# Layer norm, windowed rotary attention, and routed plus shared experts

A Trainium2 kernel in raw Bass, and a series of changes to it. Each change is traced through the code, then its result is given.

The kernel handles 4 batches of 512 tokens as 16 tiles of 128, with one program per engine: `tensor`, `scalar`, `vector`, `gpsimd` and `sync`. Order between engines comes from the named semaphores in `SEMAPHORES`, which also order steps within one engine where its queue order is not enough. Each normalised tile is transposed and projected by PE into `proj_bank(T)`; the scalar engine copies out the queries and keys, the vector engine the values, and the Pool engine applies the rotary step. Queries and keys are split into bf16 parts in `qtok` and `ktok`, transposed by PE (the queries through `bank[4]`), and used for scores, exponentials and weighted values. Tokens are then scattered by expert into blocks of 128 rows, run through the routed experts, and joined with the shared expert and the attention output.

## The inputs

The reference program's inputs, by name, type and shape:

~~~text
L0_attn_x: float32 [4, 512, 256]
L0_attn_Wq: float32 [256, 256]
L0_attn_Wk: float32 [256, 16]
L0_attn_Wv: float32 [256, 16]
L0_attn_Wo: float32 [256, 256]
L0_attn_bo: float32 [256]
L0_ffn_router_w: float32 [256, 64]
L0_ffn_router_bias: float32 [64]
L0_ffn_wg: float32 [64, 256, 64]
L0_ffn_wu: float32 [64, 256, 64]
L0_ffn_wd: float32 [64, 64, 256]
L0_ffn_swg: float32 [2, 256, 256]
L0_ffn_swu: float32 [2, 256, 256]
L0_ffn_swd: float32 [2, 256, 256]
~~~

## The kernel

This version passes the check below. Parts that the changes do not touch are left out, as marked.

~~~python
import itertools
from contextlib import ExitStack
import numpy as np
import concourse.bass as bass
from concourse import mybir
B, L, D = 4, 512, 256
H, HD = 16, 16
ROT = HD // 4
WINDOW = 64
ROPE_BASE = 10000.0
MASKED = -1.0e9
E, F, TOPK = 64, 64, 4
S, HS = 2, 256
P = 128
NT = B * L // P
TPB = L // P
NC = D // P
QB = P // WINDOW
NBLK = NT * TOPK + E - 1
NQK = (H + 1) * HD
NPROJ = NQK + HD + E
FC = S * HS // P
QPARTS = (0, 0, 0, 1, 1, 2)
KPARTS = (0, 1, 2, 0, 1, 0)
SROWS = len(QPARTS) * HD
MROWS = 2
GT = 2
WE = 2 * NC * F
EPS = 1e-5
def layout_constants():
    pos = np.arange(L, dtype=np.float32)
    inv = np.exp(-np.log(np.float32(ROPE_BASE)) * (np.arange(0, 2 * ROT, 2).astype(np.float32) / np.float32(2 * ROT))).astype(np.float32)
    theta = (pos[:, None] * inv[None, :]).astype(np.float32)
    part = np.arange(P)
    rows = lambda a: np.ascontiguousarray(a.reshape(TPB, P, ROT).transpose(1, 0, 2).reshape(P, TPB * ROT))
    f32 = {
# ... lines 37 to 39 left out
        "ends": np.tile(P * np.arange(E), (P, 1)),
        "row": P * part[:, None],
        "half": (part // F)[:, None],
    }
    q, j = part % WINDOW, np.arange(P)
    band = (j[None, :] > q[:, None]) & (j[None, :] <= q[:, None] + WINDOW)
    first = band & (j[None, :] >= WINDOW)
    top = (part < WINDOW)[:, None]
    cost = lambda ok: np.where(ok, 0.0, MASKED)
    b16 = {
        "identb": np.eye(P),
        "mask": cost(band),
        "mask_first": cost(first),
        "maskT": np.where(top, cost(band), 0.0),
        "maskT_first": np.where(top, cost(first), 0.0),
        "spread": np.tile(np.where(top, np.eye(P)[:, :WINDOW], 0.0), (1, H // 2)),
        "before": (part[:, None] < part[None, :]),
        "ones": np.ones((P, P)),
        "ramp": np.tile(np.arange(P), (P, 1)),
    }
    pack = lambda d: ({n: a.shape[1] for n, a in d.items()}, np.concatenate([np.asarray(a, np.float32) for a in d.values()], 1))
    w32, a32 = pack(f32)
    w16, a16 = pack(b16)
    return (w32, a32), (w16, (a16.view(np.uint32) >> 16).astype(np.uint16))
SEMAPHORES = (
    "x0 x1 x2 x3 c32 router wproj c16 bias scattered wsh wshd wo v1_0 v1_1 v1_2 v1_3 placed0 placed1 bo aT_stored0 aT_stored1 "
    "w0 w1 w2 w3 w4 w5 w6 w7 wdn aT_back0 aT_back1 aT_back2 aT_back3 acc0 acc1 acc2 acc3 xrow0 xrow1 xrow2 xrow3 xrow4 xrow5 xrow6 xrow7 y0 y1 y2 y3 y4 y5 out "
    "x_T logits proj q_T k_T by_query max_T by_key weighted o_T a_T shared projected g_T up down "
    "totals ranked expert_row "
    "root xT_out logit proj_qk expo q_part q_out exp o_out aT th gT_out silu y_out "
    "stats moments var scaled rs normed proj_v biased route member totals_read rank_read slots "
    "q_left_late diag wslice shifted gate k_out max mpart max_out rden a_tok ah hs h y_out_dve based sum "
    "v_fill fill prep roped k_split q_left weights begun "
).split() + [f"fetched{T}" for T in range(NT - 1)] + [f"last_fetched{k}" for k in range(TOPK)]
def columns(t, widths):
    r, o = {}, 0
    for n, w in widths.items():
        r[n] = t[:, o:o + w]
        o += w
    return r
class Region:
    def __init__(self, t):
        self.t, self.o = t, 0
    def take(self, n, dt=mybir.dt.float32):
        wide = dt in (mybir.dt.float32, mybir.dt.int32, mybir.dt.uint32)
        words = n if wide else n // 2
        v = self.t[:, self.o:self.o + words]
        self.o += words
        assert self.o <= self.t.shape[1], (self.o, self.t.shape)
        return v if dt == mybir.dt.float32 else v.bitcast(dt)
def build(nc, x, Wq, Wk, Wv, Wo, bo, router_w, router_bias, wg, wu, wd, swg, swu, swd, c32, c16, w32, w16, out):
    f32, bf16, f16 = mybir.dt.float32, mybir.dt.bfloat16, mybir.dt.float16
    i32, u32 = mybir.dt.int32, mybir.dt.uint32
    ALU, ACT, AX = mybir.AluOpType, mybir.ActivationFunctionType, mybir.AxisListType
    ctx = ExitStack()
    s = {n: ctx.enter_context(nc.semaphore("s_" + n)) for n in SEMAPHORES}
    def sb(name, shape, dt=f32):
        return ctx.enter_context(nc.sbuf_tensor(name, shape, dt))
    psum = ctx.enter_context(nc.psum_tensor("bank", [P, 8 * 512], f32))
    bank = [psum[:, i * 512:(i + 1) * 512] for i in range(8)]
    cf, cb = sb("cf", [P, c32.shape[1]]), sb("cb", [P, c16.shape[1]], bf16)
    xnT = sb("xnT", [P, NC, NT * P])
    wall = sb("wall", [P, E * WE])
    wdn = sb("wdn", [P, E // 2 * D])
    xall = sb("xall", [P, NT * TOPK * D])
    spare = sb("spare", [P, 4864])
    bias_sb = sb("bias_sb", [P, E])
    pos_f = sb("pos_f", [P, NT, TOPK])
    slot_i, y_row = sb("slot_i", [P, NT, TOPK], i32), sb("y_row", [P, NT, TOPK], i32)
    gate = sb("gate", [P, NT, TOPK])
    wslice = sb("wslice", [1, 3, P], i32)
    halfmask = sb("halfmask", [P, P])
    small = sb("small", [P, 1152])
    aT_d = nc.dram_tensor("aT_d", (NT, P, D), f32, kind="Internal").ap()
    xs_d = nc.dram_tensor("xs_d", (NT * P * TOPK, D), f32, kind="Internal").ap()
    y_d = nc.dram_tensor("y_d", (NBLK * P, D), f32, kind="Internal").ap()
    k32, k16 = columns(cf, w32), columns(cb, w16)
    ident, identb = k32["ident"], k16["identb"]
    sm = Region(small)
    stats = sm.take(TPB * 6).rearrange("p (t s) -> p t s", s=6)
    mv = sm.take(NT * 2).rearrange("p (t s) -> p t s", s=2)
    var, rstd, newt = sm.take(NT), sm.take(NT), sm.take(NT)
    top8 = sm.take(NT * 8).rearrange("p (t k) -> p t k", k=8)
    arg8 = sm.take(NT * 8, u32).rearrange("p (t k) -> p t k", k=8)
    pick = sm.take(TOPK * NT, bf16).rearrange("p (k t) -> p k t", k=TOPK)
    total, ends, starts, cmp = sm.take(E), sm.take(E), sm.take(2 * E), sm.take(E)
    starts = starts.rearrange("p (i e) -> p i e", i=2)
    blk_expert, unread = sm.take(1), sm.take(1)
    esum, emax = sm.take(NT), sm.take(NT)
    brow = sm.take(2 * P)
    diag, onesf = brow[:, 0:P], brow[:, P:2 * P]
    EG = 8
    GW = EG * WE
    x_b = x.rearrange("b (t p) d -> b p t d", p=P)
    xio = Region(wall[:, 6 * GW:])
    x_in = [xio.take(TPB * D).rearrange("p (t d) -> p t d", d=D) for _ in range(B)]
    early = Region(spare)
    x_n = [early.take(TPB * D).rearrange("p (t d) -> p t d", d=D) for _ in range(B)]
# ... lines 138 to 146 left out
    SCORES_AT = ar.o // D
    NQ = 3
    qS = ar.take(NQ * H * P, bf16).rearrange("p (a w h q) -> p a w h q", a=NQ, w=QB, h=H)
    kS = ar.take(2 * (WINDOW + L), bf16).rearrange("p (a n) -> p a n", a=2)
    v0 = ar.take(NT * 32).rearrange("p (t d) -> p t d", d=32)
    v1 = ar.take(NT * 32).rearrange("p (t d) -> p t d", d=32)
    probs = [ar.take(H * WINDOW) for _ in range(2)]
# ... lines 154 to 159 left out
    rt = Region(wdn)
    logit = rt.take(NT * E).rearrange("p (t e) -> p t e", e=E)
    biased = rt.take(NT * E).rearrange("p (t e) -> p t e", e=E)
    onehot = rt.take(TOPK * NT * E, bf16).rearrange("p (k t e) -> p k t e", k=TOPK, e=E)
    member = rt.take(NT * E, bf16).rearrange("p (t e) -> p t e", e=E)
    product = rt.take(NT * E).rearrange("p (t e) -> p t e", e=E)
    expo = biased
    NX, NB, NY, NW = 8, 3, 6, 4
    rg = Region(spare)
# ... lines 169 to 175 left out
    XB = NT * TOPK
# ... lines 177 to 179 left out
    GN = GT * P
# ... lines 181 to 186 left out
    LATE_AT = af.o // D + E - 1
# ... lines 188 to 195 left out
    PER_T = QB * 2
    LOADS = {"wproj": 3 * 16, "wsh": 2 * S * 16, "wo": 4 * 16, "w": 2 * NC * 16, "wdn": E // EG * 16}
    XT = lambda T: (T + 1) * PER_T
    last_fill = 1 + 2
    def shared_units():
        for g in range(NT // GT + 1):
            for k in range(FC):
                if g < NT // GT:
                    yield "hidden", g * FC + k
                if g and k % 2:
                    yield "project", (g - 1) * GT + k // 2
    FIRST = 4
    FIRST_STEPS, ROUTE = 5, ((2, 0, 1, 1, 1), (3, 2, 2, 1, 1), (2, 1, 1, 1, 1))
    route_at = lambda T: ROUTE[T] if T < len(ROUTE) else (1, 0, 1, 0, 0)
    MEMBERS_AT, SLOTS_AT = 10, 22
    NORM = ((0,), (1,), (2, 3))
    LEFT_LATE = 5
    def left(T, part):
        if T < LEFT_LATE:
            return s["q_left"], 2 * T + part + 1
        return s["q_left_late"], 2 * (T - LEFT_LATE) + part + 1
    PROJECT = 6
    proj_bank = lambda T: bank[(4, 5, 6, 7, 5)[T] if T < 5 else 7]
    on_dve = lambda i: i < XB and i % 3 == 2
    N_Y_ACT = sum(not on_dve(i) for i in range(NBLK))
    def y_copied(i):
        done = sum(on_dve(j) == on_dve(i) for j in range(i + 1))
        return (s["y_out_dve"] if on_dve(i) else s["y_out"]), done
    y_bank = lambda i: bank[5 + i % 2][:, 0:D]
    def tensor(pe):
        small_reader, wide_reader = [], []
        def wide_free():
            for sem, n in wide_reader[-1]:
                pe.wait_ge(sem, n)
        def small_free():
            if small_reader:
                sem, n = small_reader[-1]
                pe.wait_ge(sem, n)
        def transpose_x(T):
            b, t = divmod(T, TPB)
            if T == 0:
                pe.wait_ge(s["c32"], 16)
            pe.wait_ge(s["normed"], T + 1)
            if T >= 2:
                pe.wait_ge(s["xT_out"], T - 1)
            pe.transpose(bank[T % 2][:, 0:P], x_n[b][:, t, 0::NC], ident)
            pe.transpose(bank[T % 2][:, P:2 * P], x_n[b][:, t, 1::NC], ident).then_inc(s["x_T"], 1)
        def logits(T):
            if T == 0:
                pe.wait_ge(s["router"], 16)
            pe.wait_ge(s["xT_out"], T + 1)
            for c in range(NC):
                ins = pe.matmul(bank[2 + T // 8][:, T % 8 * E:(T % 8 + 1) * E], xnT[:, c, T * P:(T + 1) * P],
                                wproj[:, c, NQK + HD:], start=c == 0, stop=c == NC - 1)
            ins.then_inc(s["logits"], 1)
        def project(T):
            if T == 0:
                pe.wait_ge(s["wproj"], LOADS["wproj"])
            if T == 4:
                pe.wait_ge(s["proj_qk"], 2)
                pe.wait_ge(s["proj_v"], 2)
            if T == 5:
                pe.wait_ge(s["proj_qk"], 4)
                pe.wait_ge(s["proj_v"], 4)
            if T > 5:
                wide_free()
            for c in range(NC):
                ins = pe.matmul(proj_bank(T)[:, 0:NQK + HD], xnT[:, c, T * P:(T + 1) * P], wproj[:, c, 0:NQK + HD],
                                start=c == 0, stop=c == NC - 1)
            ins.then_inc(s["proj"], 1)
            if T >= 5:
                wide_reader.append(((s["proj_qk"], T + 1), (s["proj_v"], T + 1)))
        def stack(T, i):
            if T == 0 and i == 0:
                pe.wait_ge(s["c16"], 16)
            if i == 0:
                pe.wait_ge(s["q_part"], 3 * T + 3)
            if T or i:
                pe.wait_ge(s["q_out"], 2 * T + i)
            o = bank[4][:, :].bitcast(bf16).rearrange("p (h n) -> p h n", n=P)
            for h in range(8):
                ins = pe.transpose(o[0:SROWS, h, :], qtok[T % 2][:, 8 * i + h, :, :].rearrange("p c d -> p (c d)"), identb)
            ins.then_inc(s["q_T"], 1)
        def stack_k(T):
            pe.wait_ge(s["k_split"], T // TPB + 1)
            small_free()
            pe.transpose(small16[0:SROWS + MROWS, 0:P], ktok[:, T, :], identb).then_inc(s["k_T"], 1)
            small_reader.append((s["k_out"], T + 1))
        def maxima(T, w):
            b, t = divmod(T, TPB)
            at = t * P + w * WINDOW
            if w == 0:
                pe.wait_ge(s["k_out"], T + 1)
                pe.wait_ge(s["q_out"], 2 * T + 2)
            n = PER_T * T + 2 * w
            if n:
# ... lines 292 to 302 left out
        def place(T):
            pe.wait_ge(s["mpart"], 2 * T + 2)
            small_free()
            pe.transpose(small16[0:MROWS * H, 0:P], negmax[T % 2].rearrange("p m n -> p (m n)"),
                         identb).then_inc(s["max_T"], 1)
            small_reader.append((s["max_out"], T + 1))
        def scores(T, w):
# ... lines 310 to 314 left out
            if T == 0 and w == 0:
                pe.wait_ge(s["biased"], 2)
                pe.wait_ge(s["logit"], 2)
            for e in range(2):
                n = PER_T * T + 2 * w + e
                if n >= 2:
                    pe.wait_ge(s["exp"], n - 1)
                pe.matmul(bank[2 + e][:, :], m, k16["spread"], start=True, stop=False)
                pe.matmul(bank[2 + e][:, :].rearrange("p (g q) -> p g q", g=8), kS[0:SROWS + MROWS, b % 2, at:at + P],
                          qS[0:SROWS + MROWS, T % NQ, w, 8 * e:8 * e + 8, :], start=False,
                          stop=True).then_inc(s["by_key"], 1)
        def weigh(T, w):
            n = QB * T + w
            pe.wait_ge(s["exp"], 2 * n + 2)
            if w == 1:
                v = v0[:, T, :]
            else:
# ... lines 332 to 334 left out
                if T:
                    pe.wait_ge(s["o_out"], T)
                else:
                    pe.wait_ge(s["rank_read"], 2)
# ... lines 339 to 342 left out
        def tokens(T):
            pe.wait_ge(s["o_out"], T + 1)
            small_free()
            for g in range(4):
                ins = pe.transpose(small_bank[:, g * P:(g + 1) * P], oT[:, g, :], ident)
            ins.then_inc(s["o_T"], 1)
            small_reader.append((s["a_tok"], T + 1))
        def attention(T):
            pe.wait_ge(s["a_tok"], T + 1)
            for c in range(NC):
                ins = pe.transpose(small_bank[:, c * P:(c + 1) * P], a_tok[:, c * P:(c + 1) * P], ident)
            ins.then_inc(s["a_T"], 1)
            small_reader.append((s["aT"], T + 1))
        def rank(i):
            ranks = bank[7 - 2 * i][:, :].rearrange("p (t e) -> p t e", e=E)
            pe.matmul(ranks, k16["before"], member[:, 8 * i:8 * i + 8, :], start=True, stop=False, skip_group_check=True)
            for t in range(7):
                ins = pe.matmul(ranks[:, t + 1:, :], k16["ones"],
                                member[:, 8 * i + t, :].unsqueeze(1).to_broadcast([P, 7 - t, E]),
                                start=False, stop=t == 6, skip_group_check=True)
            ins.then_inc(s["ranked"], 1)
        def routing():
            for _ in range(MEMBERS_AT):
                yield
            pe.wait_ge(s["member"], 1)
            small_free()
            for i in range(2):
                for t in range(8):
                    ins = pe.matmul(small_bank[:, i * E:(i + 1) * E], k16["ones"], member[:, 8 * i + t, :],
                                    start=t == 0, stop=t == 7)
            ins.then_inc(s["totals"], 1)
            small_reader.append((s["totals_read"], 1))
            wide_free()
            pe.wait_ge(s["proj_v"], 5)
            for i in range(2):
                rank(i)
            wide_reader.append(((s["rank_read"], 1),))
            for _ in range(SLOTS_AT - MEMBERS_AT - 1):
                yield
            yield
            wide_free()
            pe.wait_ge(s["diag"], 1)
            pe.matmul(bank[7][:, 0:P], onesf, diag, start=True, stop=True).then_inc(s["expert_row"], 1)
            wide_reader.append(((s["wslice"], 1),))
            yield
        def shared():
            banks = [bank[i] for i in (0, 4, 7, 1, 2)]
            reader = [None] * len(banks)
            for n, (kind, i) in enumerate(shared_units()):
# ... lines 392 to 406 left out
                else:
# ... lines 408 to 413 left out
                    for c in range(NC):
                        pe.matmul(o[:, 0:D], aT[:, T, c, :], wo_sb[:, c, :], start=c == 0, stop=False)
                    pe.wait_ge(s["hs"], (T // GT + 1) * FC)
                    for k in range(FC):
# ... lines 418 to 421 left out
        def turn(b):
            pe.wait_ge(s[f"xrow{b % NX}"], (b // NX + 1) * 16)
            if b >= 2:
                pe.wait_ge(s["gT_out"], b - 1)
            elif b == 0:
                pe.wait_ge(s["max"], XT(NT - 1))
# ... lines 428 to 432 left out
        def find_block(i):
            if i == 0:
                pe.wait_ge(s["wslice"], 1)
            if i % 4 == 0 and i < NBLK:
                pe.load(block_reg[i // 4 % 2], wslice[0:1, 2, i:i + 4])
        def up(i):
            if i == 0:
                pe.wait_ge(s["exp"], XT(NT - 1))
            pe.wait_ge(s["gT_out"], min(i, XB - 1) + 1)
            if i >= NB:
                pe.wait_ge(s["h"], i - NB + 1)
# ... lines 444 to 450 left out
        def find_down(i):
            if i % 4 == 0 and i < NBLK:
                pe.load(down_reg[i // 4 % 2], wslice[0:1, 1, i:i + 4])
        def down(i):
            if i == 0:
                pe.wait_ge(s["aT"], NT)
                pe.wait_ge(s["o_out"], NT)
                pe.wait_ge(s["wdn"], LOADS["wdn"])
            pe.wait_ge(s["h"], i + 1)
            if i >= 2:
                sem, n = y_copied(i - 2)
                pe.wait_ge(sem, n)
            o = pe.snap(down_reg[i // 4 % 2][i % 4], min_val=0, max_val=(E // 2 - 1) * D)
            pe.matmul(y_bank(i), hT[i % NB], wdn[:, bass.ds(o, D)], start=True, stop=True).then_inc(s["down"], 1)
        for T in range(NT):
            transpose_x(T)
            if T >= 1:
                logits(T - 1)
            if T == 2:
                project(0)
            if T == 8:
                project(1)
        logits(NT - 1)
        for T in range(2, PROJECT):
            project(T)
            if T == 3:
                pe.wait_ge(s["proj_qk"], 1)
                pe.wait_ge(s["proj_v"], 1)
                stack(0, 0)
        stack(0, 1)
        stack_k(0)
        stack_k(1)
        route = routing()
        for _ in range(FIRST_STEPS):
            next(route)
        for T in range(NT + 2):
            steps = route_at(T)
            last = 0 < T <= NT
            if T < NT:
                maxima(T, 0)
            if T + 1 < NT:
                stack(T + 1, 0)
            if T > 1:
                tokens(T - 2)
            if last:
                scores(T - 1, 0)
            for _ in range(steps[0]):
                next(route, None)
            if T < NT:
                maxima(T, 1)
            if T > 1:
                attention(T - 2)
            if T + 1 < NT:
                stack(T + 1, 1)
            if last:
# ... lines 506 to 527 left out
        for i in range(NBLK + 4):
# ... lines 529 to 536 left out
            find_block(i + 1)
        pe.wait_ge(s["q_out"], 2 * NT)
        shared()
    def scalar(act):
        act.dma_start(cf[:, :], c32).then_inc(s["c32"], 16)
        act.dma_start(wproj[:, :, NQK + HD:], rows(router_w)).then_inc(s["router"], 16)
        def root(n):
            ts = slice(NORM[n][0] * TPB, (NORM[n][-1] + 1) * TPB)
            act.wait_ge(s["var"], n + 1)
            act.activation(newt[:, ts], var[:, ts], ACT.Sqrt).then_inc(s["root"], 1)
        def copy_xT(T):
            act.wait_ge(s["x_T"], T + 1)
            act.activation(xnT[:, :, T * P:(T + 1) * P], bank[T % 2][:, 0:D].rearrange("p (c n) -> p c n", c=NC),
                           ACT.Copy).then_inc(s["xT_out"], 1)
        def copy_qk(T):
            act.wait_ge(s["proj"], T + 1)
            act.activation(qk[:, T].rearrange("p h d -> p (h d)"), proj_bank(T)[:, 0:NQK], ACT.Copy).then_inc(s["proj_qk"], 1)
        def copy_logits(i):
            act.wait_ge(s["biased"], i + 1)
            act.activation(logit[:, 8 * i:8 * i + 8, :], bank[2 + i][:, :].rearrange("p (t e) -> p t e", e=E),
                           ACT.Copy).then_inc(s["logit"], 1)
        def cast(T, part):
            q, qt = qk[:, T, 0:H, :], qtok[T % 2]
            n, first = QPARTS.count(part), QPARTS.index(part)
            if part == 0:
                if T >= 2:
                    act.wait_ge(s["q_T"], 2 * (T - 2) + 2)
                act.wait_ge(s["roped"], T + 1)
            else:
                act.wait_ge(*left(T, part - 1))
            source = q if part == 0 else rest[part - 1]
            act.activation(qt[:, :, first:first + n, :], source.unsqueeze(2).to_broadcast([P, H, n, HD]),
                           ACT.Copy).then_inc(s["q_part"], 1)
        def stack(T, i):
            act.wait_ge(s["q_T"], 2 * T + i + 1)
            if T >= NQ and i == 0:
                act.wait_ge(s["by_key"], XT(T - NQ))
            o = bank[4][:, :].bitcast(bf16).rearrange("p (h n) -> p h n", n=P)
            act.activation(qS[0:SROWS, T % NQ, :, 8 * i:8 * i + 8, :],
                           o[0:SROWS].rearrange("p h (w q) -> p w h q", w=QB), ACT.Copy).then_inc(s["q_out"], 1)
        def scores(T, w):
            n = QB * T + w
            for e in range(2):
                if n >= 2 and e == 0:
                    act.wait_ge(s["weighted"], n - 1)
                act.wait_ge(s["by_key"], 2 * n + e + 1)
                act.activation(probs[n % 2][:, e * 512:(e + 1) * 512], bank[2 + e][:, :], ACT.Exp).then_inc(s["exp"], 1)
        def output(T):
            act.wait_ge(s["weighted"], QB * T + 2)
            if T:
                act.wait_ge(s["o_T"], T)
            act.activation(oT.rearrange("p g (w q) -> p w g q", w=QB),
                           bank[5][:, :].rearrange("p (w g q) -> p w g q", w=QB, g=4), ACT.Copy).then_inc(s["o_out"], 1)
        def attention(T):
            act.wait_ge(s["a_T"], T + 1)
            if T >= 2:
                act.wait_ge(s[f"aT_stored{T % 2}"], T // 2 * 16)
            act.activation(aTb[T % 2], small_bank[:, 0:D].rearrange("p (c n) -> p c n", c=NC), ACT.Copy).then_inc(s["aT"], 1)
        def routing():
            for _ in range(SLOTS_AT + 2):
                yield
            act.wait_ge(s["shifted"], 1)
            act.activation(expo, expo, ACT.Exp).then_inc(s["expo"], 1)
            yield
        def shared():
            banks = [bank[i] for i in (0, 4, 7, 1, 2)]
            for n, (kind, i) in enumerate(shared_units()):
                if kind == "hidden":
                    act.wait_ge(s["shared"], i + 1)
                    if i >= 2:
                        act.wait_ge(s["ah"], i - 1)
                    act.activation(th[i % 2], banks[n % len(banks)][:, 0:GN], ACT.Tanh, scale=0.5).then_inc(s["th"], 1)
        def turn(b):
            if b == 0:
                act.wait_ge(s["q_left_late"], 2 * (NT - LEFT_LATE))
                act.wait_ge(s["q_part"], 3 * NT)
                act.wait_ge(s["k_T"], NT)
            elif b == SCORES_AT:
# ... lines 615 to 617 left out
            act.wait_ge(s["g_T"], b + 1)
            act.activation(xall[:, b * D:(b + 1) * D], bank[7 * (b % 2)][:, 0:D], ACT.Copy).then_inc(s["gT_out"], 1)
        def silu(i):
            act.wait_ge(s["up"], i + 1)
            if i >= NB:
                act.wait_ge(s["h"], i - NB + 1)
            act.activation(sg[i % NB][0:F], bank[1 + i % NB][0:F, 0:P], ACT.Silu).then_inc(s["silu"], 1)
        def copy_y(i):
            if on_dve(i):
                return
            act.wait_ge(s["down"], i + 1)
            if i >= NY:
                act.wait_ge(s[f"y{i % NY}"], i // NY * 16)
            act.activation(yb[i % NY], y_bank(i), ACT.Copy).then_inc(s["y_out"], 1)
        act.wait_ge(s["v_fill"], 3)
        act.activation(unread, v0[:, 0, 0:1], ACT.Sqrt)
        root(0)
        for T in range(NT):
            copy_xT(T)
            if T == 1:
                root(1)
            if T == 5:
                root(2)
            if T == 3:
                copy_qk(0)
            if T == 9:
                copy_qk(1)
            if T == 11:
                cast(0, 0)
        act.activation(unread, var[:, 0:1], ACT.Exp)
        copy_qk(2)
        copy_qk(3)
        cast(0, 1)
        cast(0, 2)
        cast(1, 0)
        copy_qk(4)
        stack(0, 0)
        cast(1, 1)
        copy_qk(5)
        stack(0, 1)
        cast(1, 2)
        for i in range(2):
            copy_logits(i)
        route = routing()
        for _ in range(FIRST_STEPS):
            next(route)
        for T in range(NT + 2):
            last = 0 < T <= NT
            if T + 1 < NT:
                stack(T + 1, 0)
            if T + 2 < NT:
                cast(T + 2, 0)
            if last:
                scores(T - 1, 0)
            if T > 1:
                attention(T - 2)
            if T + 2 < NT:
                cast(T + 2, 1)
            if T + 1 < NT:
                stack(T + 1, 1)
            if last:
                scores(T - 1, 1)
            if T + 2 < NT:
                cast(T + 2, 2)
            if last:
                output(T - 1)
# ... lines 684 to 692 left out
        for i in range(NBLK + 4):
# ... lines 694 to 697 left out
            if 1 <= i <= NBLK:
                silu(i - 1)
        shared()
    def vector(dve):
        rs_n = [0]
        def rs(ins):
            rs_n[0] += 1
            ins.then_inc(s["rs"], 1)
            dve.wait_ge(s["rs"], rs_n[0])
        def moments(b):
            dve.wait_ge(s[f"x{b}"], 16)
            for t in range(TPB):
                dve.bn_stats(stats[:, t, :], x_in[b][:, t, :]).then_inc(s["stats"], 1)
            for t in range(TPB):
                dve.wait_ge(s["stats"], b * TPB + t + 1)
                dve.bn_aggr(mv[:, b * TPB + t, :], stats[:, t, :]).then_inc(s["moments"], 1)
        def variance(n):
            ts = slice(NORM[n][0] * TPB, (NORM[n][-1] + 1) * TPB)
            dve.wait_ge(s["moments"], ts.stop)
            dve.tensor_scalar(var[:, ts], mv[:, ts, 1], EPS, None, ALU.add).then_inc(s["var"], 1)
        def scale(n):
            ts = slice(NORM[n][0] * TPB, (NORM[n][-1] + 1) * TPB)
            dve.wait_ge(s["root"], n + 1)
            rs(dve.reciprocal(rstd[:, ts], newt[:, ts]))
            rs(dve.tensor_tensor(newt[:, ts], rstd[:, ts], rstd[:, ts], ALU.mult))
            rs(dve.tensor_tensor(newt[:, ts], newt[:, ts], var[:, ts], ALU.mult))
            rs(dve.tensor_scalar(newt[:, ts], newt[:, ts], -0.5, 1.5, ALU.mult, ALU.add))
            dve.tensor_tensor(rstd[:, ts], rstd[:, ts], newt[:, ts], ALU.mult).then_inc(s["scaled"], 1)
        def normalize(b, n):
            dve.wait_ge(s["scaled"], n + 1)
            for t in range(TPB):
                T = b * TPB + t
                dve.tensor_scalar(x_n[b][:, t, :], x_in[b][:, t, :], mv[:, T, 0:1], rstd[:, T:T + 1],
                                  ALU.subtract, ALU.mult).then_inc(s["normed"], 1)
        def copy_v(T):
            dve.wait_ge(s["proj_qk"], T + 1)
            dve.tensor_copy(v0[:, T, 0:HD], proj_bank(T)[:, NQK:NQK + HD]).then_inc(s["proj_v"], 1)
        def stack(T):
            b, t = divmod(T, TPB)
            dve.wait_ge(s["k_T"], T + 1)
            if t == 0 and b >= 2:
                dve.wait_ge(s["by_key"], XT((b - 1) * TPB - 1))
            dve.tensor_copy(kS[0:SROWS + MROWS, b % 2, WINDOW + t * P:WINDOW + (t + 1) * P],
                            small16[0:SROWS + MROWS, 0:P]).then_inc(s["k_out"], 1)
        def leave(T, part):
            q, qt = qk[:, T, 0:H, :], qtok[T % 2]
            dve.wait_ge(s["q_part"], 3 * T + part + 1)
            if part:
                dve.wait_ge(s["q_left_late"], 2 * (T - LEFT_LATE) + 1)
            dve.tensor_tensor(rest[part], q if part == 0 else rest[0], qt[:, :, QPARTS.index(part), :],
                              ALU.subtract).then_inc(s["q_left_late"], 1)
        def maxima(T, w):
            for e in range(2):
                dve.wait_ge(s["by_query"], PER_T * T + 2 * w + e + 1)
                dve.tensor_reduce(maxf[T % 2][:, w * 8 + 4 * e:w * 8 + 4 * e + 4],
                                  bank[e][:, :].rearrange("p (g n) -> p g n", g=4), AX.X, ALU.max,
                                  negate=True).then_inc(s["max"], 1)
        def split(T):
            m, f = negmax[T % 2], maxf[T % 2]
            dve.wait_ge(s["max"], XT(T))
            if T >= 2:
                dve.wait_ge(s["max_T"], T - 1)
            dve.tensor_copy(m[:, 0, :], f).then_inc(s["mpart"], 1)
            dve.wait_ge(s["mpart"], 2 * T + 1)
            dve.tensor_tensor(m[:, 1, :], f, m[:, 0, :], ALU.subtract).then_inc(s["mpart"], 1)
        def place(T):
            dve.wait_ge(s["max_T"], T + 1)
            if T >= 2:
                dve.wait_ge(s[f"placed{T % 2}"], T // 2 * MROWS * 16)
            dve.tensor_copy(negmaxT[T % 2][0:MROWS * H, :], small16[0:MROWS * H, 0:P]).then_inc(s["max_out"], 1)
# ... lines 768 to 777 left out
        def chain(ins):
            route_n[0] += 1
            ins.then_inc(s["route"], 1)
            dve.wait_ge(s["route"], route_n[0])
        over_tiles = lambda v: v.unsqueeze(1).to_broadcast([P, NT, E])
        over_k = lambda v: v.unsqueeze(2).to_broadcast([P, NT, TOPK])
        def routing():
# ... lines 785 to 856 left out
            yield
            dve.wait_ge(s["logit"], 2)
            chain(dve.tensor_reduce(emax, logit, AX.X, ALU.max))
            dve.tensor_tensor(expo, logit, emax.unsqueeze(2).to_broadcast([P, NT, E]),
                              ALU.subtract).then_inc(s["shifted"], 1)
            yield
            yield
            dve.wait_ge(s["expo"], 1)
            chain(dve.tensor_reduce(esum, expo, AX.X, ALU.add))
            chain(dve.reciprocal(esum, esum))
# ... lines 867 to 876 left out
        def hidden(i):
            u = bank[1 + i % NB][F:P, 0:P]
            dve.wait_ge(s["silu"], i + 1)
            if i >= NB:
                dve.wait_ge(s["down"], i - NB + 1)
            for half in (slice(0, F), slice(F, P)):
                ins = dve.scalar_tensor_tensor(hT[i % NB][half], u, halfmask[half, i:i + 1], sg[i % NB][0:F],
                                               ALU.mult, ALU.mult)
            ins.then_inc(s["h"], 1)
        def copy_y(i):
            if not on_dve(i):
                return
            dve.wait_ge(s["down"], i + 1)
            if i >= NY:
                dve.wait_ge(s[f"y{i % NY}"], i // NY * 16)
            dve.tensor_copy(yb[i % NY], y_bank(i)).then_inc(s["y_out_dve"], 1)
        def shared():
            banks = [bank[i] for i in (0, 4, 7, 1, 2)]
            for n, (kind, i) in enumerate(shared_units()):
                o = banks[n % len(banks)]
                if kind == "hidden":
                    g, k = divmod(i, FC)
                    dve.wait_ge(s["th"], i + 1)
                    if i >= 2:
                        dve.wait_ge(s["hs"], i - 1)
                    dve.scalar_tensor_tensor(ah[i % 2], th[i % 2], 1.0, o[:, 0:GN], ALU.add, ALU.mult).then_inc(s["ah"], 1)
                    dve.wait_ge(s["ah"], i + 1)
                    if k == 0 and g >= 2:
# ... lines 905 to 907 left out
                else:
                    T = i
# ... lines 910 to 954 left out
        for T in range(NT + 2):
# ... lines 956 to 972 left out
            if late:
                leave(T + 2, 1)
            if T < NT:
                place(T)
# ... lines 977 to 989 left out
    def gpsimd(pool):
        pool.memset(v0[:, :, :], 1.0).then_inc(s["v_fill"], 1)
        pool.memset(v1[:, :, :], 1.0).then_inc(s["v_fill"], 1)
        pool.wait_ge(s["v_fill"], 2)
# ... lines 994 to 999 left out
        def prep(ins):
            prep_n[0] += 1
            ins.then_inc(s["prep"], 1)
            pool.wait_ge(s["prep"], prep_n[0])
        def prepare_k(b):
            ts = slice(b * TPB, (b + 1) * TPB)
            pool.wait_ge(s["proj_qk"], (b + 1) * TPB)
            k = qk[:, ts, H, :]
            x1, x2 = k[:, :, 0:ROT], k[:, :, ROT:2 * ROT]
            cs = k32["cos"].rearrange("p (t d) -> p t d", d=ROT)
            sn = k32["sin"].rearrange("p (t d) -> p t d", d=ROT)
            pool.tensor_tensor(krope[0], x1, cs, ALU.mult)
            pool.tensor_tensor(krope[1], x2, sn, ALU.mult)
            pool.tensor_tensor(krope[2], x1, sn, ALU.mult)
            prep(pool.tensor_tensor(krope[3], x2, cs, ALU.mult))
            pool.tensor_tensor(x1, krope[0], krope[1], ALU.subtract)
            prep(pool.tensor_tensor(x2, krope[2], krope[3], ALU.add))
            prep(pool.tensor_scalar(k, k, HD ** -0.5, None, ALU.mult))
            parts = ktok[:, ts, 0:SROWS].rearrange("p t (i d) -> p t i d", d=HD)
            twice = lambda v: v.unsqueeze(2).to_broadcast([P, TPB, 2, HD])
            pool.tensor_copy(parts[:, :, 0:4:3, :], twice(k))
            prep(pool.tensor_copy(parts[:, :, 5, :], k))
            prep(pool.tensor_tensor(krest[0], k, parts[:, :, 5, :], ALU.subtract))
            prep(pool.tensor_copy(parts[:, :, 1:5:3, :], twice(krest[0])))
            prep(pool.tensor_tensor(krest[1], krest[0], parts[:, :, 1, :], ALU.subtract))
            pool.tensor_copy(parts[:, :, 2, :], krest[1]).then_inc(s["k_split"], 1)
        def rotate(T):
            t = T % TPB
            pool.wait_ge(s["proj_qk"], T + 1)
            q = qk[:, T, 0:H, :]
            x12 = q[:, :, 0:2 * ROT].rearrange("p h (i d) -> p h i d", i=2)
            over = lambda v: v[:, t * ROT:(t + 1) * ROT].unsqueeze(1).unsqueeze(1).to_broadcast([P, H, 2, ROT])
            if T:
                pool.wait_ge(s["roped"], T)
            pool.tensor_tensor(rope[0], x12, over(k32["cos"]), ALU.mult)
            prep(pool.tensor_tensor(rope[1], x12, over(k32["sin"]), ALU.mult))
            pool.tensor_tensor(x12[:, :, 0], rope[0][:, :, 0], rope[1][:, :, 1], ALU.subtract)
            pool.tensor_tensor(x12[:, :, 1], rope[0][:, :, 1], rope[1][:, :, 0], ALU.add).then_inc(s["roped"], 1)
        def leave(T, part):
            q, qt = qk[:, T, 0:H, :], qtok[T % 2]
            pool.wait_ge(s["roped"], T + 1)
            pool.wait_ge(s["q_part"], 3 * T + part + 1)
            if part:
                pool.wait_ge(s["q_left"], 2 * T + 1)
            pool.tensor_tensor(rest[part], q if part == 0 else rest[0], qt[:, :, QPARTS.index(part), :],
                               ALU.subtract).then_inc(s["q_left"], 1)
        def scatter():
            pool.wait_ge(s["slots"], 1)
            pool.wait_ge(s["normed"], NT)
            for T in range(NT):
                b, t = divmod(T, TPB)
                for k in range(TOPK):
                    pool.indirect_dma_start(out=xs_d, out_offset=bass.IndirectOffsetOnAxis(ap=slot_i[:, T, k:k + 1], axis=0),
                                            in_=x_n[b][:, t, :], in_offset=None).then_inc(s["scattered"], 16)
                    yield
        expert_reg = [ctx.enter_context(pool.register(f"expert{i}")) for i in range(4)]
        def pick_weights(i):
            if i == 0:
                pool.wait_ge(s["wslice"], 1)
                pool.wait_ge(s["scattered"], NT * TOPK * 16)
            if i < E and i % EG == 0:
                pool.wait_ge(s[f"w{i // EG}"], LOADS["w"])
            if i >= NW:
                pool.wait_ge(s["up"], i - NW + 1)
            if i % 4 == 0:
                pool.load(expert_reg, wslice[0:1, 0, i:i + 4])
            o = pool.snap(expert_reg[i % 4], min_val=0, max_val=(E - 1) * WE)
            pool.tensor_copy(wcur[i % NW], wall[:, bass.ds(o, WE)]).then_inc(s["weights"], 1)
        pool.wait_ge(s["c32"], 16)
        rotate(0)
        rotate(1)
        leave(0, 0)
        leave(0, 1)
        prepare_k(0)
        for part in range(2):
            leave(1, part)
        rotate(2)
        slots = scatter()
        for T in range(NT + 2):
            if 3 <= T < NT:
                pool.wait_ge(s["by_query"], XT(T - 1))
            if T + 3 < NT:
                rotate(T + 3)
            if T % TPB == 2 and T + 2 < NT:
                prepare_k(T // TPB + 1)
            if T + 2 < LEFT_LATE:
                for part in range(2):
                    leave(T + 2, part)
            if T >= 2:
                for _ in range(2 if T == 2 else 5):
                    next(slots, None)
        for _ in slots:
            pass
        for i in range(NBLK):
            pick_weights(i)
        pool.wait_ge(s["weights"], NBLK)
        for i in range(NBLK - NY, NBLK):
            pool.wait_ge(s[f"y{i % NY}"], (i // NY + 1) * 16)
        pool.wait_ge(s["up"], NBLK)
        pool.wait_ge(s["bo"], 16)
        for T in range(NT):
            for k in range(TOPK):
# ... lines 1102 to 1109 left out
    def sync(sp):
# ... lines 1111 to 1130 left out
        def load_v1(b):
            ts = slice(b * TPB, (b + 1) * TPB)
            sp.wait_ge(s["proj_v"], (b + 1) * TPB)
            sp.dma_start(v1[WINDOW:P, ts, 0:HD], v0[0:WINDOW, ts, 0:HD]).then_inc(s[f"v1_{b}"], 16)
            sp.dma_start(v1[0:WINDOW, b * TPB + 1:(b + 1) * TPB, 0:HD],
                         v0[WINDOW:P, b * TPB:(b + 1) * TPB - 1, 0:HD]).then_inc(s[f"v1_{b}"], 16)
        def load_down():
            for j in range(0, E // 2, EG):
                for h in range(2):
                    e = h * E // 2 + j
                    sp.dma_start(wdn_v[h * F:(h + 1) * F, j:j + EG], wd[e:e + EG].rearrange("j f d -> f j d")).then_inc(s["wdn"], 16)
                    yield
        def place(T):
            sp.wait_ge(s["max_out"], T + 1)
            if T >= NQ:
                sp.wait_ge(s["by_key"], XT(T - NQ))
            for i in range(MROWS):
                dst = qS[SROWS + i:SROWS + i + 1, T % NQ, :, :, :].rearrange("o w (g i) q -> o (w g) (i q)", i=2)
                sp.dma_start(dst, negmaxT[T % 2][i * H:(i + 1) * H, :]).then_inc(s[f"placed{T % 2}"], 16)
        def store_aT(T):
            sp.wait_ge(s["aT"], T + 1)
            sp.dma_start(aT_d[T], aTb[T % 2].rearrange("p c n -> p (c n)")).then_inc(s[f"aT_stored{T % 2}"], 16)
        def load_block(b):
            if b == 0:
                sp.wait_ge(s["scattered"], NT * TOPK * 16)
                sp.wait_ge(s["gate"], 1)
            if b >= NX:
                sp.wait_ge(s["g_T"], b - NX + 1)
            sp.dma_start(xrow[b % NX], xs_d[b * P:(b + 1) * P, :]).then_inc(s[f"xrow{b % NX}"], 16)
# ... lines 1160 to 1162 left out
        DOWN_AT = 10
# ... lines 1164 to 1178 left out
        def store_y(i):
            sem, n = y_copied(i)
            sp.wait_ge(sem, n)
            sp.dma_start(y_d[i * P:(i + 1) * P, :], yb[i % NY]).then_inc(s[f"y{i % NY}"], 16)
# ... lines 1183 to 1226 left out
_INS = ["x", "Wq", "Wk", "Wv", "Wo", "bo", "router_w", "router_bias", "wg", "wu", "wd", "swg", "swu", "swd"]
def kernel(**inputs):
# ... lines 1229 to 1235 left out
    args = [nc.dram_tensor(n, a.shape, mybir.dt.from_np(a.dtype), kind="ExternalInput").ap() for n, a in arrays.items()]
    out = nc.dram_tensor("out_0", (B, L, D), mybir.dt.float32, kind="ExternalOutput").ap()
# ... lines 1238 to 1241 left out
~~~

## The check

Each version is built for the chip and then run in the instruction-level simulator with its race detector on. The run must end, and the outputs must be finite and agree with the reference within bounds. A version can fail by a data race (a PSUM bank conflict among them), a semaphore race, a deadlock, NaN or inf, wrong values, a read of memory that it has not written, or a refusal by the build. The simulator fills memory that was never written with NaN and refuses most reads of bytes that still belong to an earlier tile.

## Change 1, to the kernel above

~~~diff
--- before.py
+++ after.py
@@ -474,10 +474,10 @@
         for T in range(2, PROJECT):
             project(T)
             if T == 3:
-                pe.wait_ge(s["proj_qk"], 1)
-                pe.wait_ge(s["proj_v"], 1)
                 stack(0, 0)
         stack(0, 1)
+        pe.wait_ge(s["proj_qk"], 4)
+        pe.wait_ge(s["proj_v"], 4)
         stack_k(0)
         stack_k(1)
         route = routing()
@@ -648,14 +648,14 @@
         copy_qk(2)
         copy_qk(3)
         cast(0, 1)
+        cast(1, 0)
         cast(0, 2)
-        cast(1, 0)
         copy_qk(4)
+        cast(1, 1)
         stack(0, 0)
-        cast(1, 1)
         copy_qk(5)
+        cast(1, 2)
         stack(0, 1)
-        cast(1, 2)
         for i in range(2):
             copy_logits(i)
         route = routing()
@@ -1069,11 +1069,11 @@
         rotate(0)
         rotate(1)
         leave(0, 0)
+        prepare_k(0)
         leave(0, 1)
-        prepare_k(0)
-        for part in range(2):
-            leave(1, part)
+        leave(1, 0)
         rotate(2)
+        leave(1, 1)
         slots = scatter()
         for T in range(NT + 2):
             if 3 <= T < NT:
~~~

It moves the PE waits on `proj_qk` and `proj_v` from before `stack(0, 0)` to before `stack_k(0)`, raising them to 4, and reorders early casts, stacks, `prepare_k(0)`, `leave` and `rotate(2)`. Two things are to be checked: whether `copy_v(0)` has finished reading `bank[4]` before `stack(0, 0)` writes it, and whether `q_part` at 3 means that all three parts of `qtok[0]` are written.

`project(0)` fills `bank[4]`. `copy_qk(0)` reads columns 0 to 271 and raises `proj_qk`; `copy_v(0)`, on the vector engine, waits for that, reads columns 272 to 287 and raises `proj_v`. `stack(0, 0)` writes `bank[4]` again, and its waits are `c16` at 16 and `q_part` at 3. `q_part` counts scalar casts, which for tiles 0 and 1 wait on the Pool counters `roped` and `q_left`. Every PE wait on `proj_v`, the moved one at 4 and those from `project(4)` on, stands after `stack(0, 0)`.

Nothing therefore holds the transposes behind the read by `copy_v(0)`. The Trainium skill's page "PSUM — Partial Sum Buffer" says the hardware does not arbitrate two engines in one bank and quadrant, and a colliding read returns wrong data.

The casts now run (0, 0), (0, 1), (1, 0), (0, 2), so `q_part` is 3 before part 2 of `qtok[0]` is written. That second fault pairs the transpose with a write still queued behind `cast(1, 0)`. `copy_v(0)`, released by `proj_qk` at 1, already precedes it, so the bank conflict is met first.

Verdict: it fails with a data race.

Result: the version failed with a data race.

~~~text
PsumBankConflict: PSUM bank conflict (core 0): PE WRITE(bank) and the earlier DVE READ(bank) both use PSUM bank 4, partitions 0-31, and nothing orders them: the earlier instruction is DVE instruction #69 and engine PE is only synchronized with DVE instructions through #66. Two engines may not access one 2048-byte PSUM bank within the same 32-partition quadrant at the same time, reads included and whether or not their bytes overlap (here partitions 0-127 on DVE and 0-95 on PE): the bank is one single-ported RAM per partition and the hardware does not arbitrate. On trn2 the NEFF runs to completion and NRT reports TRAINIUM_NC_ERROR_TYPE_PSUM_COLLISION (NRT_EXEC_COMPLETED_WITH_ERR, code 1004), a colliding read can return corrupted data and a colliding Activation or DVE write is mostly dropped; measured for every pairing of a PE write, an Activation read or write and a DVE read or write in one block, clean across quadrants and across banks. Order the two with a semaphore wait, or put them on different banks. (neuron-cc's scheduler fences such pairs, in a pass concourse does not run; Tile serializes the accesses to each PSUM bank.)
[cut]
~~~

## Change 2, to the kernel above

~~~diff
--- before.py
+++ after.py
@@ -474,10 +474,10 @@
         for T in range(2, PROJECT):
             project(T)
             if T == 3:
-                pe.wait_ge(s["proj_qk"], 1)
-                pe.wait_ge(s["proj_v"], 1)
                 stack(0, 0)
         stack(0, 1)
+        pe.wait_ge(s["proj_qk"], 4)
+        pe.wait_ge(s["proj_v"], 4)
         stack_k(0)
         stack_k(1)
         route = routing()
@@ -644,18 +644,18 @@
                 copy_qk(1)
             if T == 11:
                 cast(0, 0)
-        act.activation(unread, var[:, 0:1], ACT.Exp)
+        act.activation(unread, v0[:, 0, 0:1], ACT.Exp)
         copy_qk(2)
         copy_qk(3)
         cast(0, 1)
+        cast(1, 0)
         cast(0, 2)
-        cast(1, 0)
         copy_qk(4)
+        cast(1, 1)
         stack(0, 0)
-        cast(1, 1)
         copy_qk(5)
+        cast(1, 2)
         stack(0, 1)
-        cast(1, 2)
         for i in range(2):
             copy_logits(i)
         route = routing()
@@ -1069,11 +1069,11 @@
         rotate(0)
         rotate(1)
         leave(0, 0)
+        prepare_k(0)
         leave(0, 1)
-        prepare_k(0)
-        for part in range(2):
-            leave(1, part)
+        leave(1, 0)
         rotate(2)
+        leave(1, 1)
         slots = scatter()
         for T in range(NT + 2):
             if 3 <= T < NT:
~~~

It moves and raises PE waits on `proj_qk` and `proj_v`, reorders early scalar and gpsimd steps, and makes the `ACT.Exp` activation into `unread` read `v0`. Two things are to be checked: whether `q_part` at 3 tells `stack(0, 0)` that `cast(0, 2)` has written `qtok[0]`, and whether that read of `v0[:, 0, 0:1]` is ordered against the write by `copy_v(0)`.

The scalar queue now holds `cast(0, 0)`, `cast(0, 1)`, `cast(1, 0)`, `cast(0, 2)`, each raising `q_part` by one. `stack(0, 0)` waits for 3, and the third increment comes from `cast(1, 0)`, which writes `qtok[1]`. Part 2 of `qtok[0]` is still unwritten, so the count does not cover it.

`copy_v(0)` writes `v0[:, 0, 0:HD]` after one wait, `proj_qk` at 1, which `copy_qk(0)` raises at `T == 3` of the scalar loop. The `ACT.Sqrt` read of `v0` stands before that copy on a strict FIFO queue and is covered. The `ACT.Exp` read stands after the whole loop and carries no wait on `proj_v`. The same bytes are read and written with nothing between them: a data race. The value goes only into `unread`, so this pair would not harm a chip.

It is met first because the `ACT.Exp` step is queued ahead of two casts that `stack(0, 0)` needs. Behind that gate also lies a third fault: `stack(0, 0)` overwrites `bank[4]` without waiting for `copy_v(0)`.

Verdict: it fails with a data race.

Result: the version failed with a data race.

~~~text
RaceCondition: Single-core race (core 0)
WRITE(xall) without proper synchronization with prior op READ(xall) which is Activation instruction #26, but this WRITE is only synchronized with Activation instructions through #25.
Prior Instruction I-6120 : ACT Activation out=[dt.float32@small_set+713:[[1152, 128], [1, 1]]] in=[dt.float32@xall_set+11984:[[16384, 128], [1, 1]], 0, 1, 0] func=ActivationFunctionType.Exp 
Current Instruction I-7628 : DVE TensorCopy wait:S[s_proj_qk]>=1 out=[dt.float32@xall_set+11984:[[16384, 128], [1, 16]]] in=[dt.float32@bank_set+2320:[[4096, 128], [1, 16]]]  update:S[s_proj_v]++1
~~~

## Change 3, to the kernel above

~~~diff
--- before.py
+++ after.py
@@ -1069,11 +1069,11 @@
         rotate(0)
         rotate(1)
         leave(0, 0)
+        prepare_k(0)
         leave(0, 1)
-        prepare_k(0)
-        for part in range(2):
-            leave(1, part)
+        leave(1, 0)
         rotate(2)
+        leave(1, 1)
         slots = scatter()
         for T in range(NT + 2):
             if 3 <= T < NT:
~~~

In `gpsimd` it places `prepare_k(0)` before `leave(0, 1)` and `rotate(2)` between `leave(1, 0)` and `leave(1, 1)`. Two things are to be checked: whether `prepare_k(0)` can get `proj_qk` at 4 without the scalar engine first needing the `q_left` count from `leave(0, 1)`, and whether `rest[0]` keeps what `leave(0, 0)` wrote until `leave(0, 1)` has read it.

`prepare_k(0)` waits for `proj_qk` at 4. The scalar engine issues `copy_qk(0)` at `T == 3`, `copy_qk(1)` at `T == 9`, `cast(0, 0)` at `T == 11`, then `copy_qk(2)` and `copy_qk(3)`, and only then `cast(0, 1)`. Of these, `cast(0, 0)` needs `roped` at 1 from `rotate(0)`, which Pool issues earlier. The first scalar step that needs `leave(0, 1)` is `cast(0, 2)`, waiting for `q_left` at 2. All four copies precede it, and PE issues `project(0)` to `project(3)`, which they read, before `stack(0, 0)`, its first step that waits on `q_part`, so no circle closes.

`leave(0, 0)` writes `rest[0]`, and `leave(0, 1)` waits for `q_left` at 1 before reading it. Between them `prepare_k(0)` writes `krope`, `krest`, `ktok` and head `H` of `qk`. The next writer of `rest[0]` is `leave(1, 0)`, waiting for `q_part` at 4. The third increment is `cast(0, 2)`, which itself waited for `leave(0, 1)`, so that read is over.

Across `rotate(2)`, `leave(1, 1)` still waits for `q_part` at 5 and `q_left` at 3. `rotate(2)` waits for `roped` at 2 and writes `rope` and tile 2 of `qk`.

Verdict: it passes the check.

Result: the version passed the check.

## Change 4, on top of change 3

~~~diff
--- before.py
+++ after.py
@@ -644,18 +644,18 @@
                 copy_qk(1)
             if T == 11:
                 cast(0, 0)
-        act.activation(unread, var[:, 0:1], ACT.Exp)
+        act.activation(unread, v0[:, 0, 0:1], ACT.Exp)
         copy_qk(2)
         copy_qk(3)
         cast(0, 1)
+        cast(1, 0)
         cast(0, 2)
-        cast(1, 0)
         copy_qk(4)
+        cast(1, 1)
         stack(0, 0)
-        cast(1, 1)
         copy_qk(5)
+        cast(1, 2)
         stack(0, 1)
-        cast(1, 2)
         for i in range(2):
             copy_logits(i)
         route = routing()
@@ -1029,8 +1029,6 @@
             q = qk[:, T, 0:H, :]
             x12 = q[:, :, 0:2 * ROT].rearrange("p h (i d) -> p h i d", i=2)
             over = lambda v: v[:, t * ROT:(t + 1) * ROT].unsqueeze(1).unsqueeze(1).to_broadcast([P, H, 2, ROT])
-            if T:
-                pool.wait_ge(s["roped"], T)
             pool.tensor_tensor(rope[0], x12, over(k32["cos"]), ALU.mult)
             prep(pool.tensor_tensor(rope[1], x12, over(k32["sin"]), ALU.mult))
             pool.tensor_tensor(x12[:, :, 0], rope[0][:, :, 0], rope[1][:, :, 1], ALU.subtract)
~~~

It reorders the scalar engine's early casts and stacks, makes the `ACT.Exp` activation into `unread` read `v0`, and removes the `roped` wait from `rotate`. Two things are to be checked: whether each `rotate` writes `rope[0]` and `rope[1]` only after the previous one has read them, and whether `q_part` at 3 tells `stack(0, 0)` that `cast(0, 2)` has written `qtok[0]`.

`rotate(0)` writes `rope[0]` and `rope[1]`, passes its `prep` wait, then issues a subtract and an add that read both; only the add raises `roped`. `rotate(1)` follows and begins by writing `rope[0]`. With the `roped` wait gone, before that write it waits only for `proj_qk` at 2, raised by `copy_qk(1)` at `T == 9`, which needs nothing from `rotate(0)`.

So no counted wait puts the subtract's read of `rope[0]` before the new write, and the race detector has a data race. The Trainium skill's "GPSIMD Engine Reference" gives each Q7 core its own 16 partitions and starts its next instruction when its share of the last is finished, so on a chip this overwrite stays in order.

`q_part` reaches 3 by `cast(0, 0)`, `cast(0, 1)` and `cast(1, 0)`, so `stack(0, 0)` may read `qtok[0]` before `cast(0, 2)` writes part 2. The `ACT.Exp` read of `v0` is likewise unordered with `copy_v(0)`. Both come later: the `ACT.Exp` step and `cast(0, 1)` stand behind the scalar loop, while `rotate(1)` is released at `T == 9`.

Verdict: it fails with a data race.

Result: the version failed with a data race.

~~~text
RaceCondition: Single-core race (core 0)
WRITE(xall) without proper synchronization with prior op READ(xall) which is Pool instruction #14, but this WRITE is only synchronized with Pool instructions through #13.
Prior Instruction I-9166 :  PL TensorTensor wait:S[s_prep]>=1 out=[dt.float32@xall_set:[[16384, 128], [16, 16], [1, 4]]] in=[dt.float32@xall_set+7568:[[16384, 128], [8, 16], [1, 4]], dt.float32@xall_set+7700:[[16384, 128], [8, 16], [1, 4]]] op=AluOpType.subtract 
Current Instruction I-9169 :  PL TensorTensor wait:S[s_proj_qk]>=2 out=[dt.float32@xall_set+7568:[[16384, 128], [1, 128]]] in=[dt.float32@xall_set+272:[[16384, 128], [16, 16], [1, 8]], dt.float32@cf_set+132:[[226, 128], [0, 16], [0, 2], [1, 4]]] op=AluOpType.mult 
~~~
